# A change to a kernel

A Trainium2 kernel in Tile. Each change is traced through the code before it is run; then its result is given, and at the end why.

## The inputs

From the reference program:

~~~python
kernel_name = 'mk_seq_preln_d1_jaxref_r4_9ed6d1'
_drawn_inputs = setup_inputs
def setup_inputs(seed: int=0):
    np.random.seed(seed)
    _w = jnp.asarray
    def _L0_attn_setup():
        import jax, jax.numpy as jnp
        import numpy as np
        DIM = 256
        HEADS = 16
        DIM_HEAD = 64
        DIM_INNER = HEADS * DIM_HEAD
        def rms_norm(x, gamma):
            eps = 1e-12
            norm = jnp.maximum(jnp.linalg.norm(x, axis=-1, keepdims=True), eps)
            return x / norm * x.shape[-1] ** 0.5 * (gamma + 1.0)
        key = jax.random.key(seed)
        k1, k2, k3 = jax.random.split(key, 3)
        x = jax.random.normal(k1, (2, 512, DIM), dtype=jnp.float32)
        gamma = jnp.zeros((DIM,), dtype=jnp.float32)
        w_qkv = jax.random.normal(k2, (DIM, DIM_INNER * 3), dtype=jnp.float32) * DIM ** (-0.5)
        w_out = jax.random.normal(k3, (DIM_INNER, DIM), dtype=jnp.float32) * DIM_INNER ** (-0.5)
        return {'x': x, 'gamma': gamma, 'w_qkv': w_qkv, 'w_out': w_out}
    _L0_attn_in = _L0_attn_setup()
    def _L0_ffn_setup():
        import jax, jax.numpy as jnp
        import numpy as np
        NUM_EXPERTS = 8
        TOP_K = 2
        key = jax.random.key(seed)
        ks = jax.random.split(key, 4)
        B, S, H, F = (4, 1024, 256, 1024)
        x = jax.random.normal(ks[0], (B, S, H), dtype=jnp.float32)
        router_w = jax.random.normal(ks[1], (H, NUM_EXPERTS), dtype=jnp.float32) * 0.02
        w1 = jax.random.normal(ks[2], (H, F), dtype=jnp.float32) * 0.02
        b1 = jnp.zeros((F,), dtype=jnp.float32)
        w2 = jax.random.normal(ks[3], (F, H), dtype=jnp.float32) * 0.02
        b2 = jnp.zeros((H,), dtype=jnp.float32)
        return {'x': x, 'router_w': router_w, 'w1': w1, 'b1': b1, 'w2': w2, 'b2': b2}
    _L0_ffn_in = _L0_ffn_setup()
    _d = {'L0_attn_x': _L0_attn_in['x'], 'L0_attn_gamma': _L0_attn_in['gamma'], 'L0_attn_w_qkv': _L0_attn_in['w_qkv'], 'L0_attn_w_out': _L0_attn_in['w_out'], 'L0_ffn_router_w': _L0_ffn_in['router_w'], 'L0_ffn_w1': _L0_ffn_in['w1'], 'L0_ffn_b1': _L0_ffn_in['b1'], 'L0_ffn_w2': _L0_ffn_in['w2'], 'L0_ffn_b2': _L0_ffn_in['b2']}
    _x0 = _d['L0_attn_x']
    _d['L0_attn_x'] = jax.random.normal(jax.random.fold_in(jax.random.key(seed), 1), (8, 512, 256), dtype=_x0.dtype)
    del _x0
    return _d
def setup_inputs(seed=0):
    import zlib
    import numpy as np
    out = dict(_drawn_inputs(seed))
    spreads = {'L0_attn_gamma': (0.0, 0.416), 'L0_ffn_b1': (0.0, 0.1), 'L0_ffn_b2': (0.0, 0.1)}
    factors = {'L0_ffn_router_w': 8.0}
    for name, (base, spread) in spreads.items():
        noise = np.random.default_rng([zlib.crc32(name.encode()), seed]).standard_normal(out[name].shape)
        drawn = base * np.exp(spread * noise) if base else spread * noise
        out[name] = jnp.asarray(drawn.astype(out[name].dtype))
    for name, factor in factors.items():
        out[name] = (out[name] * factor).astype(out[name].dtype)
    return out
~~~

## The kernel

This version passes the check below.

~~~python
from contextlib import ExitStack
from math import log
import concourse.bass as bass
import concourse.tile as tile
from concourse import mybir
from concourse.bass import ts
from concourse.masks import make_identity
from concourse._compat import with_exitstack
F32 = mybir.dt.float32
F32R = mybir.dt.float32r
F16 = mybir.dt.float16
BF16 = mybir.dt.bfloat16
U32 = mybir.dt.uint32
AF = mybir.ActivationFunctionType
ALU = mybir.AluOpType
AX = mybir.AxisListType
PSUM = bass.MemoryType.PSUM
DRAM = bass.MemoryType.DRAM
HEADS = 16
DH = 64
LN_EPS = 1e-5
NORM_EPS = 1e-12
P = 128
LAG = 6
RING = 2
VW = 130
WARM = 80
EARLY = 6
HLB, HTB = 4, 6
XB = 3
class Ordered:
    def __init__(self, tc, engine, on=False):
        self.tc, self.engine, self.on, self.last = tc, engine, on, None
    def __getattr__(self, name):
        method = getattr(self.engine, name)
        def issue(*args, **kw):
            i = method(*args, **kw)
            if self.on:
                if self.last is not None:
                    self.tc.add_manual_dep(
                        i.ins, self.last.name,
                        mybir.DependencyInfo(
                            mybir.DependencyClass.NoSync, mybir.DependencyReason.DATA
                        ),
                        reason="order",
                    )
            self.last = i.ins
            return i
        return issue
class Core:
    def __init__(self, tc):
        nc = tc.nc
        self.tensor = Ordered(tc, nc.tensor, True)
        self.vector, self.scalar = Ordered(tc, nc.vector), Ordered(tc, nc.scalar)
        self.gpsimd, self.sync = Ordered(tc, nc.gpsimd), Ordered(tc, nc.sync)
    def keep_order(self, on):
        for e in (self.vector, self.scalar, self.gpsimd, self.sync):
            e.on = on
@with_exitstack
def preln_block(
    ctx: ExitStack,
    tc: tile.TileContext,
    x: bass.AP,
    gamma: bass.AP,
    w_qkv: bass.AP,
    w_out: bass.AP,
    router_w: bass.AP,
    w1: bass.AP,
    b1: bass.AP,
    w2: bass.AP,
    b2: bass.AP,
    out: bass.AP,
):
    nc = Core(tc)
    nc.keep_order(True)
    B, S, D = x.shape
    INNER = HEADS * DH
    NE = router_w.shape[1]
    NF = w1.shape[1] // P
    NT = S // P
    NC = D // P
    NP = HEADS // 2
    NTA = B * NT
    const = ctx.enter_context(tc.tile_pool(name="const", bufs=1))
    stat = ctx.enter_context(tc.tile_pool(name="stat", bufs=1))
    tiny = ctx.enter_context(tc.tile_pool(name="tiny", bufs=3))
    stage = ctx.enter_context(tc.tile_pool(name="stage", bufs=6))
    dram = ctx.enter_context(tc.tile_pool(name="dram", bufs=1, space=DRAM))
    xr = x.rearrange("b (t p) d -> b p t d", p=P)
    outr = out.rearrange("b (t p) d -> b p t d", p=P)
    xs = {}
    def load_x(b, queues=(nc.sync,)):
        xs[b] = const.tile([P, NT, D], F32, tag="x", name=f"x{b}", bufs=XB)
        for i, q in enumerate(queues):
            rows = ts(i, NT // len(queues))
            q.dma_start(out=xs[b][:, rows, :], in_=xr[b][:, rows, :])
    def staged(name, src, eng, shape=(NC, 512)):
        t = stage.tile([P, *shape], F32, tag="stage", name=name)
        eng.dma_start(out=t, in_=src)
        return t
    wqkv_r = w_qkv.rearrange("(c p) f -> p c f", p=P)
    load_x(0, (nc.sync, nc.scalar))
    gam = const.tile([P, NC], F32, name="gam")
    nc.sync.dma_start(out=gam, in_=gamma.rearrange("(c p) -> p c", p=P))
    raw = {}
    for name, off, eng in (
        ("q0", 0, nc.scalar), ("k0", INNER, nc.sync), ("v0", 2 * INNER, nc.sync),
        ("v1", 2 * INNER + 512, nc.sync), ("q1", 512, nc.sync), ("k1", INNER + 512, nc.sync),
    ):
        raw[name] = staged(f"w_{name}", wqkv_r[:, :, off : off + 512], eng)
    for b in range(1, XB):
        load_x(b)
    w_r = const.tile([P, NC, NE], F32, name="w_r")
    b_1 = const.tile([P, NF], F32, name="b_1")
    b_2 = const.tile([P, D], F32, name="b_2")
    def load_small():
        nc.sync.dma_start(out=w_r, in_=router_w.rearrange("(c p) e -> p c e", p=P))
        nc.sync.dma_start(out=b_1, in_=b1.rearrange("(c p) -> p c", p=P))
        nc.sync.dma_start(out=b_2, in_=b2.partition_broadcast(P))
    ident = const.tile([P, P], F32, name="ident")
    make_identity(tc.nc, ident)
    halves = const.tile([P, 2, NT], F32, name="halves")
    nc.vector.memset(halves[:, 0, :], -0.5)
    nc.vector.memset(halves[:, 1, :], 0.5)
    ones = const.tile([P, P], F32, name="ones")
    nc.vector.memset(ones, 1.0)
    gam1 = const.tile([P, NC], F32, name="gam1")
    first = const.tile([P, 1], F32, name="first")
    nc.scalar.activation(first, ones[:, 0:1], AF.Exp)
    wqk = [const.tile([P, NC, 2, INNER], F16, name=f"wqk{i}") for i in range(2)]
    wr = const.tile([P, NC, 2 * NE], F16, name="wr")
    w1s = const.tile([P, 2, NC, NF * P], F16, name="w1s")
    w2s = const.tile([P, 2, NF, D], F16, name="w2s")
    def split(hi, lo, src, f):
        nc.scalar.activation(hi, src, AF.Copy, scale=f)
        return lambda: nc.vector.scalar_tensor_tensor(lo, src, f, hi, ALU.mult, ALU.subtract)
    sums = {}
    def square(name, col, src, scale=1.0):
        junk = e_p.tile([P, 1024], BF16, tag="sq", name="junk", bufs=1)
        nc.scalar.activation(
            junk[:, 0 : src.shape[-1]], src, AF.Square, scale=scale,
            accum_out=sums[name][:, col[0], col[1] : col[1] + 1],
        )
    def new_sums(name, k, m):
        sums[name] = stat.tile([P, k, m], F32, name=f"sums_{name}")
    def total(name):
        _, k, m = sums[name].shape
        pn = bank("pn")[:, 0 : k * m]
        nc.tensor.matmul(
            pn, ones, sums[name].rearrange("p k m -> p (k m)"), start=True, stop=True
        )
        return pn.rearrange("p (k m) -> p k m", m=m)
    def added(name, pn):
        n2 = stat.tile([P, pn.shape[1]], F32, name=f"n2_{name}")
        nc.vector.tensor_reduce(n2, pn, AX.X, ALU.add)
        return n2
    def powers(name, n2):
        v, k = nc.vector, n2.shape[1]
        n = stat.tile([P, k], F32, name=f"n_{name}")
        v.tensor_scalar(n, n2, 1e-30, 1e36, ALU.max, ALU.min)
        u = stat.tile([P, k], U32, name=f"u_{name}")
        v.tensor_scalar(u, n.bitcast(U32), 23, None, ALU.logical_shift_right)
        v.tensor_scalar(u, u, 3, None, ALU.add)
        v.tensor_scalar(u, u, 1, None, ALU.logical_shift_right)
        s = stat.tile([P, k], U32, name=f"s_{name}")
        v.tensor_scalar(s, u, -1, 202, ALU.mult, ALU.add)
        v.tensor_scalar(s, s, 23, None, ALU.logical_shift_left)
        return s.bitcast(F32), u
    def inverses(name, u):
        v = nc.vector
        si = stat.tile(list(u.shape), U32, name=f"si_{name}")
        v.tensor_scalar(si, u, 52, None, ALU.add)
        v.tensor_scalar(si, si, 23, None, ALU.logical_shift_left)
        return si.bitcast(F32)
    factors = {}
    def with_gamma(name, s):
        f = stat.tile([P, 2, NC], F32, name=f"f_{name}")
        for i in range(2):
            nc.vector.tensor_scalar(f[:, i, :], gam1, s[:, i : i + 1], None, ALU.mult)
        return f
    def find_qk(half, n2):
        v = nc.vector
        s, u = powers(f"qk{half}", added(f"qk{half}", n2))
        factors["qk", half] = with_gamma(f"qk{half}", s)
        def rest():
            ab = stat.tile([P, 2], U32, name=f"ab_{half}")
            z = stat.tile([P, 1], U32, name=f"z_{half}")
            v.tensor_tensor(z, u[:, 0:1], u[:, 1:2], ALU.add)
            v.tensor_scalar(z, z, 101, 254, ALU.add, ALU.min)
            v.tensor_scalar(ab[:, 0:1], z, 1, None, ALU.logical_shift_right)
            v.tensor_tensor(ab[:, 1:2], z, ab[:, 0:1], ALU.subtract)
            v.tensor_scalar(ab, ab, 23, None, ALU.logical_shift_left)
            factors["out", half] = ab.bitcast(F32)
        return rest
    def find_v(n2):
        s, u = powers("v", added("v", n2))
        factors["v"] = with_gamma("v", s)
        factors["1/v"] = inverses("v", u)
    def find_o(n2):
        s, u = powers("o", added("o", n2))
        factors["o"] = s
        si = inverses("o", u)
        f = stat.tile([P, 2], F32, name="f_o")
        nc.vector.tensor_tensor(f, si[:, 0:2], factors["1/v"], ALU.mult)
        factors["1/ov"], factors["1/r"] = f, si[:, 2:3]
    def find_w(n2):
        v = nc.vector
        m = added("w", n2)
        v.tensor_scalar(m, m, 1e34, None, ALU.min)
        b2 = stat.tile([P, 1], F32, name="b2_w")
        v.tensor_scalar(b2, m[:, 1:2], 2.0, None, ALU.mult)
        v.scalar_tensor_tensor(m[:, 1:2], m[:, 0:1], 512.0, b2, ALU.mult, ALU.add)
        s, u = powers("w", m)
        si = inverses("w", u)
        f = stat.tile([P, 1], F32, name="f_w")
        v.tensor_tensor(f, si[:, 1:2], si[:, 2:3], ALU.mult)
        factors["w1"], factors["1/w1"] = s[:, 0:1], si[:, 0:1]
        factors["h"], factors["w2"], factors["1/hw2"] = s[:, 1:2], s[:, 2:3], f
    x2d = [dram.tile([P, NT, D], F32, tag=f"x2_{b}", name=f"x2_{b}") for b in range(B)]
    yTd = [dram.tile([P, NC, 2, S], F16, tag=f"yT_{b}", name=f"yT_{b}") for b in range(B)]
    comb = stat.tile([P, B, NT], F32, name="comb")
    with ExitStack() as att:
        work = att.enter_context(tc.tile_pool(name="work", bufs=1))
        e_p = att.enter_context(tc.tile_pool(name="e", bufs=3))
        hl_p = att.enter_context(tc.tile_pool(name="hl", bufs=HLB))
        o_p = att.enter_context(tc.tile_pool(name="o", bufs=2))
        ps_s = att.enter_context(tc.tile_pool(name="ps_s", bufs=2, space=PSUM))
        ps_o = att.enter_context(tc.tile_pool(name="ps_o", bufs=1, space=PSUM))
        ps_m = att.enter_context(tc.tile_pool(name="ps_m", bufs=3, space=PSUM))
        QK = [
            [work.tile([P, 2, S], F16, tag=f"{n}{r}", name=f"{n}{r}") for n in ("QT", "KT")]
            for r in range(RING)
        ]
        VT = [work.tile([P, HEADS, VW], F16, tag=f"VT{r}", name=f"VT{r}") for r in range(NT)]
        wv = [work.tile([P, NC, INNER], F16, name=f"wv{i}") for i in range(2)]
        wo = [work.tile([P, NP, D], F16, name=f"wo{i}") for i in range(2)]
        xnT, O, OT, po, hT = {}, {}, {}, {}, {}
        made = {}
        def done(*what):
            made[what] = made.get(what, 0) + 1
        def need(n, *what):
            assert made.get(what, 0) == n, (what, made.get(what))
        def bank(name):
            return ps_m.tile([P, S], F32, tag="pm", name=name)
        def part_qk(n, half, c):
            i = "qk".index(n)
            hi, lo = (w[:, c, i, ts(half, 512)] for w in wqk)
            return split(hi, lo, raw[f"{n}{half}"][:, c], factors["qk", half][:, i, c : c + 1])
        def squares(name, i, key):
            for c in range(NC):
                square(name, (i, c), raw[key][:, c, :], gam1[:, c : c + 1])
        def find(fn, *args):
            pn = total(args[-1])
            return None, lambda: fn(*args[:-1], pn)
        def find_rest(fn, *args):
            pn = total(args[-1])
            return None, lambda: fn(*args[:-1], pn)()
        def split_qk1(n, c):
            part_qk(n, 1, c)()
            done("wqk")
        def split_wv(c, j):
            cols = ts(j, 512)
            f = factors["v"][:, j, c : c + 1]
            split(wv[0][:, c, cols], wv[1][:, c, cols], raw[f"v{j}"][:, c, :], f)()
            done("wv", j)
        raw_o = {}
        def load_wo(j):
            wo_r = w_out.rearrange("(c p) d -> p c d", p=P)
            raw_o[j] = staged(f"w_o{j}", wo_r[:, ts(j, 4), :], nc.sync, (4, D))
        def square_wo(j):
            square("o", (j, 0), raw_o[j].rearrange("p c d -> p (c d)"))
        def square_wr():
            square("o", (2, 0), w_r.rearrange("p c e -> p (c e)"))
        def split_wo(k):
            j, c = divmod(k, 2)
            pairs = slice(2 * k, 2 * k + 2)
            split(
                wo[0][:, pairs, :], wo[1][:, pairs, :], raw_o[j][:, 2 * c : 2 * c + 2, :],
                factors["o"][:, j : j + 1],
            )()
            done("wo", j)
        def split_wr():
            split(wr[:, :, 0:NE], wr[:, :, NE : 2 * NE], w_r, factors["o"][:, 2:3])()
            done("wr")
        norm1, norm2 = {}, {}
        def new_norm(norm, b, tag):
            norm[b] = [tiny.tile([P, NT], F32, tag=f"{n}{tag}", name=n) for n in ("nm", "ssq")]
        def square_row(nm, ssq, xt, t):
            sq = e_p.tile([P, D], F32, tag="sq", name="sq", bufs=1)
            c = slice(t, t + 1)
            nc.scalar.activation(sq, xt[:, t, :], AF.Square, bias=nm[:, c], accum_out=ssq[:, c])
        def sums1(b, t):
            if b not in norm1:
                norm1[b] = [tiny.tile([P, NT, 2], F32, tag="mv", name="mv")]
            stats = tiny.tile([P, 6], F32, tag="stats", name="stats")
            nc.vector.bn_stats(stats, xs[b][:, t, :])
            nc.vector.bn_aggr(norm1[b][0][:, t, :], stats)
        def scale1(b):
            var = norm1[b][0][:, :, 1]
            t = tiny.tile([P, 2, NT], F32, tag="pow1", name="pow1")
            nc.vector.tensor_scalar_add(t[:, 0, :], var, LN_EPS)
            nc.vector.tensor_scalar(t[:, 1, :], var, float(D), 1e-30, ALU.mult, ALU.max)
            nc.gpsimd.tensor_tensor(t, t, halves, ALU.pow)
            norm1[b] += [None, t[:, 1, :], t[:, 0, :]]
        def scale1_rest(b):
            norm, rstd = norm1[b][2:]
            nc.vector.tensor_mul(norm, norm, rstd)
            nc.vector.tensor_scalar_max(norm, norm, NORM_EPS)
            nc.vector.reciprocal(norm, norm)
            nc.vector.scalar_tensor_tensor(norm, rstd, float(D) ** 0.5, norm, ALU.mult, ALU.mult)
        xn = {}
        def normalize(norm, b, t, tag):
            if t == 0:
                xn[tag, b] = work.tile([P, NT, D], F32, tag="xn", name=f"{tag}{b}")
            nm, _, sc = norm[b][:3]
            done("xn", tag, b)
            c = slice(t, t + 1)
            mean, op = (nm[:, t, 0:1], ALU.subtract) if tag == "x" else (nm[:, c], ALU.add)
            eng = nc.vector if (tag, b) == ("x", 0) else nc.gpsimd
            eng.tensor_scalar(
                xn[tag, b][:, t, :], xs[b][:, t, :], mean, sc[:, c], op, ALU.mult
            )
        def transpose_x(b, c):
            if c == 0:
                xnT[b] = work.tile([P, NC, 2, S], F16, tag="xnT", bufs=2, name=f"xnT{b}")
            pt = bank("pt")
            need(NT, "xn", "x", b)
            for t in range(NT):
                nc.tensor.transpose(pt[:, ts(t, P)], xn["x", b][:, t, ts(c, P)], ident)
            hi, lo = xnT[b][:, c, 0, :], xnT[b][:, c, 1, :]
            return (
                lambda: nc.scalar.copy(hi, pt),
                lambda: (nc.vector.tensor_tensor(lo, pt, hi, ALU.subtract), done("xnT", b)),
            )
        PARTS = ((0, 0), (1, 0), (0, 1))
        def make_v(b, t, j):
            pm = bank("pv")
            need(NC, "xnT", b)
            need(NC, "wv", j)
            assert b == 0 or made.get(("pv", b - 1), 0) >= 16 * (j + 1)
            k = 0
            for i, m in PARTS:
                for c in range(NC):
                    nc.tensor.matmul(
                        pm, xnT[b][:, c, i, ts(t, P)], wv[m][:, c, ts(j, 512)],
                        start=(k == 0), stop=(k == 3 * NC - 1),
                    )
                    k += 1
            vt = VT[t][:, 8 * j : 8 * j + 8, :]
            src = pm.rearrange("p (h e) -> p h e", e=DH)
            return (
                lambda: nc.scalar.copy(vt[:, :, 0:DH], src),
                lambda: (
                    nc.vector.tensor_tensor(
                        vt[:, :, DH + 2 : VW], src, vt[:, :, 0:DH], ALU.subtract
                    ),
                    done("v", b, j),
                ),
            )
        def project_qk(pair, n):
            b, p = divmod(pair, NP)
            need(NC, "xnT", b)
            if p >= NP // 2:
                need(2 * NC, "wqk")
            pm = bank("pqk")
            for k in range(3 * NC):
                c, (i, m) = k % NC, PARTS[k // NC]
                nc.tensor.matmul(
                    pm, wqk[m][:, c, n, ts(p, P)], xnT[b][:, c, i, :],
                    start=(k == 0), stop=(k == 3 * NC - 1),
                )
            dst = QK[pair % RING][n]
            hi, lo = dst[:, 0, :], dst[:, 1, :]
            def high():
                f = factors["out", p // (NP // 2)][:, n : n + 1]
                nc.scalar.activation(hi, pm, AF.Copy, scale=f)
            def low():
                f = factors["out", p // (NP // 2)][:, n : n + 1]
                nc.vector.scalar_tensor_tensor(lo, pm, f, hi, ALU.mult, ALU.subtract)
                done("qk", pair)
            return high, low
        def scores(n):
            pair, t = divmod(n, NT)
            need(2, "qk", pair)
            q, k = QK[pair % RING]
            ps = ps_s.tile([P, 2, S], F32, tag="ps", name="ps")
            for j, (i, m) in enumerate(PARTS):
                for h in range(2):
                    r = ts(h, DH)
                    nc.tensor.matmul(
                        ps[:, h, :], q[r, i, ts(t, P)], k[r, m, :], start=(j == 0), stop=(j == 2)
                    )
            mx = tiny.tile([P, 2], F32, tag="mx", name="mx", bufs=4)
            e = e_p.tile([P, 2, S], F32, tag="e", name="e")
            hl = hl_p.tile([P, 2, 2, S], F16, tag="hl", name="hl")
            hT[n] = hl_p.tile([P, 2, 2, NT, P], F16, tag="hT", name="hT", bufs=HTB)
            def top():
                nc.vector.tensor_reduce(mx, ps, AX.X, ALU.max, negate=True)
            def exp():
                for h in range(2):
                    nc.scalar.activation(e[:, h, :], ps[:, h, :], AF.Exp, bias=mx[:, h : h + 1])
            def high():
                nc.scalar.copy(hl[:, 0], e)
            def low():
                for h in range(2):
                    nc.gpsimd.tensor_tensor(hl[:, 1, h], e[:, h, :], hl[:, 0, h], ALU.subtract)
                nc.sync.dma_start(
                    out=hT[n].rearrange("p i h c q -> p (i h c) q"),
                    in_=hl.rearrange("p i h s -> p (i h s)"),
                    transpose=True,
                )
            return top, exp, high, low
        def weigh(n):
            pair, t = divmod(n, NT)
            b, p = divmod(pair, NP)
            need(NT, "v", b, p // 4)
            done("pv", b)
            if t % 2 == 0:
                po[n // 2] = ps_o.tile([P, 2, 2, DH + 1], F32, tag="po", name="po")
            dst, a = po[n // 2][:, t % 2], hT.pop(n)
            for h in range(2):
                for c in range(NT):
                    v = VT[c][:, 2 * p + h, :]
                    for i, w, m in ((0, v[:, 0 : DH + 1], DH + 1), (0, v[:, DH + 2 : VW], DH),
                                    (1, v[:, 0 : DH + 1], DH + 1)):
                        nc.tensor.matmul(
                            dst[:, h, 0:m], a[:, i, h, c, :], w,
                            start=(t % 2 == 0 and h == 0 and c == 0 and i == 0 and m == DH + 1),
                            stop=(t % 2 == 1 and h == 1 and c == NT - 1 and i == 1),
                            skip_group_check=True,
                        )
        def divide(k):
            pair, t = k // 2, k % 2 * 2
            rden = tiny.tile([P, 2, 2, 1], F32, tag="rden", name="rden")
            nc.vector.reciprocal(rden, po[k][:, :, :, DH : DH + 1])
            if t == 0:
                O[pair] = o_p.tile([P, NT, 2, DH], F32, tag="O", name=f"O{pair}")
            nc.vector.tensor_tensor(
                O[pair][:, t : t + 2], po.pop(k)[:, :, :, 0:DH],
                rden.to_broadcast([P, 2, 2, DH]), ALU.mult,
            )
            done("O", pair)
        def transpose_o(pair):
            need(2, "O", pair)
            pt = bank("pot")
            o = O.pop(pair).rearrange("p t h d -> p t (h d)")
            for t in range(NT):
                nc.tensor.transpose(pt[:, ts(t, P)], o[:, t, :], ident)
            OT[pair] = work.tile([P, 2, S], F16, tag="OT", name=f"OT{pair}", bufs=8)
            hi, lo = OT[pair][:, 0, :], OT[pair][:, 1, :]
            return (
                lambda: nc.scalar.copy(hi, pt),
                lambda: (
                    nc.vector.tensor_tensor(lo, pt, hi, ALU.subtract),
                    done("o", pair // 4),
                ),
            )
        def project(b, half, t):
            pm = bank("pp")
            need(NP // 2, "o", 2 * b + half)
            need(2, "wo", half)
            k = 0
            for i, m in PARTS:
                for p in range(half * NP // 2, (half + 1) * NP // 2):
                    o = OT[b * NP + p]
                    nc.tensor.matmul(
                        pm[:, :D], o[:, i, ts(t, P)], wo[m][:, p, :],
                        start=(k == 0), stop=(k == 3 * NP // 2 - 1),
                    )
                    k += 1
            xt, f = xs[b][:, t, :], factors["1/ov"][:, half : half + 1]
            if half == 0:
                return None, lambda: nc.vector.scalar_tensor_tensor(
                    xt, pm[:, :D], f, xt, ALU.mult, ALU.add
                )
            if t == 0:
                new_norm(norm2, b, 2)
            nm = norm2[b][0][:, t : t + 1]
            def add():
                nc.vector.scalar_tensor_tensor(
                    xt, pm[:, :D], f, xt, ALU.mult, ALU.add, accum_out=nm
                )
                nc.vector.tensor_scalar_mul(nm, nm, -1.0 / D)
                if t == NT - 1:
                    nc.gpsimd.dma_start(out=x2d[b], in_=xs[b])
            return None, add
        def square2(b, t):
            square_row(*norm2[b][:2], xs[b], t)
        def scale2(b):
            t = tiny.tile([P, NT], F32, tag="pow2", name="pow2")
            nc.vector.tensor_scalar(t, norm2[b][1], 1.0 / D, LN_EPS, ALU.mult, ALU.add)
            nc.gpsimd.tensor_tensor(t, t, halves[:, 0, :], ALU.pow)
            norm2[b].append(t)
        yTs, lgT = {}, {}
        def transpose_y(b, c):
            py = bank("py")
            need(NT, "xn", "y", b)
            for t in range(NT):
                nc.tensor.transpose(py[:, ts(t, P)], xn["y", b][:, t, ts(c, P)], ident)
            yT = work.tile([P, 2, S], F16, tag="yT", name=f"yT{b}_{c}", bufs=3)
            yTs[b, c] = yT
            hi, lo = yT[:, 0, :], yT[:, 1, :]
            def high():
                nc.scalar.copy(hi, py)
            def low():
                nc.vector.tensor_tensor(lo, py, hi, ALU.subtract)
                done("yT", b)
                nc.gpsimd.dma_start(out=yTd[b][:, c], in_=yT)
            return high, low
        def router_logits(b):
            pl = bank("pl")
            need(NC, "yT", b)
            need(1, "wr")
            for c in range(NC):
                yT = yTs.pop((b, c))
                nc.tensor.matmul(
                    pl[0 : 2 * NE, :], wr[:, c, :], yT[:, 0, :],
                    start=(c == 0), stop=False, skip_group_check=True,
                )
                nc.tensor.matmul(
                    pl[0:NE, :], wr[:, c, 0:NE], yT[:, 1, :],
                    start=False, stop=(c == NC - 1), skip_group_check=True,
                )
            lgT[b] = stage.tile([P, NC, S], F32, tag="stage", name="lgT")[0 : 2 * NE, 0, :]
            f = factors["1/r"][0 : 2 * NE, :]
            return lambda: nc.scalar.activation(lgT[b], pl[0 : 2 * NE, :], AF.Copy, scale=f), None
        def transpose_logits(b):
            pr = bank("pr")
            for t in range(NT):
                nc.tensor.transpose(
                    pr[:, ts(t, 2 * NE)], lgT[b][:, ts(t, P)], ident[0 : 2 * NE, 0 : 2 * NE]
                )
            lg = tiny.tile([P, NT, 2 * NE], F32, tag="lg", name="lg")
            lgs[b] = lg
            return None, lambda: nc.vector.tensor_copy(lg, pr[:, 0 : NT * 2 * NE])
        lgs = {}
        def route(b):
            prob = tiny.tile([P, NT, NE], F32, tag="prob", name="prob")
            one = tiny.tile([P, NT, 1], F32, tag="one", name="one")
            best = tiny.tile([P, NT, 8], F32, tag="best", name="best")
            tops, v = best[:, :, 0:2], nc.vector
            ones8 = one.to_broadcast([P, NT, NE])
            def best_of(t):
                v.max(best[:, t, :], prob[:, t, :])
            return [
                lambda: v.tensor_tensor(
                    prob, lgs[b][:, :, 0:NE], lgs[b][:, :, NE : 2 * NE], ALU.add
                ),
                lambda: v.tensor_reduce(one, prob, AX.X, ALU.max),
                lambda: v.tensor_tensor(prob, prob, ones8, ALU.subtract),
                lambda: nc.scalar.activation(prob, prob, AF.Exp),
                lambda: v.tensor_reduce(one, prob, AX.X, ALU.add),
                lambda: v.reciprocal(one, one),
                lambda: v.tensor_tensor(prob, prob, ones8, ALU.mult),
                lambda: [best_of(t) for t in range(NT)],
                lambda: v.tensor_reduce(one, tops, AX.X, ALU.add),
                lambda: v.reciprocal(one, one),
                lambda: v.tensor_tensor(tops, tops, one.to_broadcast([P, NT, 2]), ALU.mult),
                lambda: v.tensor_reduce(comb[:, b, :], tops, AX.X, ALU.add),
            ]
        routes = {}
        def route_step(b, k):
            if k == 0:
                routes[b] = route(b)
            routes[b][k]()
        def both(fn, *args):
            for part in fn(*args):
                if part is not None:
                    part()
        cold = e_p.tile([P, 256], F16, tag="sq", name="cold", bufs=1)
        nc.gpsimd.memset(cold, 0.0)
        warm = bank("warm")
        for i in range(WARM):
            nc.tensor.matmul(warm[:, 0:256], cold[:, 0:P], cold, start=True, stop=True)
        for r in range(NT):
            nc.gpsimd.memset(VT[r][:, :, DH : DH + 2], 1.0)
        for t in range(NT):
            sums1(0, t)
        nc.vector.tensor_scalar_add(gam1, gam, 1.0)
        scale1(0)
        for name, k, m in (("qk0", 2, NC), ("v", 2, NC), ("qk1", 2, NC), ("o", 3, 1), ("w", 3, 2)):
            new_sums(name, k, m)
        for i in range(2):
            squares("qk0", i, "qk"[i] + "0")
        scale1_rest(0)
        for t in range(NT):
            normalize(norm1, 0, t, "x")
        squares("v", 0, "v0")
        rest = find_qk(0, total("qk0"))
        parts = [transpose_x(0, c) for c in range(NC)]
        lows = [part_qk("q", 0, c) for c in range(NC)]
        for high, _ in parts:
            high()
        lows += [part_qk("k", 0, c) for c in range(NC)]
        for _, low in parts:
            low()
        for low in lows:
            low()
        rest()
        squares("v", 1, "v1")
        for high, low in [project_qk(0, n) for n in range(2)]:
            high()
            low()
        lows = [find(find_v, "v")[1]]
        NS = B * NP * NT
        units = {}
        def at(step, pos, fn, *args):
            step += pos == "d"
            units.setdefault((step, pos), []).append((fn, args))
        def square_w(n, j):
            i = (0, 2)[n - 1]
            t = raw_w[n, j].rearrange("p c d -> p (c d)")
            square("w", (i, j), t)
        def square_b1():
            square("w", (1, 0), b_1)
            nc.vector.memset(sums["w"][:, 1, 1:2], 0.0)
        raw_w = {}
        def load_w(n, j):
            if n == 1:
                src = w1.rearrange("(c p) f -> p c f", p=P)[:, :, ts(j, 512)]
                raw_w[n, j] = staged(f"w_1{j}", src, nc.sync)
            else:
                src = w2.rearrange("(c p) d -> p c d", p=P)[:, ts(j, 4), :]
                raw_w[n, j] = staged(f"w_2{j}", src, nc.sync, (4, D))
        def split_w(n, j, i):
            t = raw_w[n, j]
            if n == 1:
                cols = ts(j, 512)
                split(w1s[:, 0, i, cols], w1s[:, 1, i, cols], t[:, i, :], factors["w1"])()
            else:
                r, q = slice(4 * j + 2 * i, 4 * j + 2 * i + 2), slice(2 * i, 2 * i + 2)
                split(w2s[:, 0, r, :], w2s[:, 1, r, :], t[:, q, :], factors["w2"])()
        for c in range(NC):
            at(0, "e", split_wv, c, 0)
            at(1, "e", split_wv, c, 1)
            at(3, "e", split_qk1, "q", c)
            at(3, "e", split_qk1, "k", c)
        for i in range(2):
            at(1, "d", squares, "qk1", i, "qk"[i] + "1")
        at(2, "b", find_rest, find_qk, 1, "qk1")
        at(2, "d", load_small)
        for j in range(2):
            at(3 + j, "d", load_wo, j)
            at(5, "d", square_wo, j)
        at(5, "d", square_wr)
        at(6, "b", find, find_o, "o")
        at(7, "d", split_wr)
        for k in range(4):
            at(8 + k, "e", split_wo, k)
        for n in (1, 2):
            for j in range(2):
                at(18 + 4 * n + 2 * j, "d", load_w, n, j)
                at(28 + 4 * n + 2 * j, "d", square_w, n, j)
                for i in range(2):
                    at(34 + 16 * n + 8 * j + 4 * i, "e", split_w, n, j, i)
        at(39, "d", square_b1)
        at(44, "b", find, find_w, "w")
        for b in range(B):
            s0 = 16 * b
            for p in range(NP):
                at(s0 + 2 * p - 2, "a", project_qk, b * NP + p, 0)
                at(s0 + 2 * p - 2, "a", project_qk, b * NP + p, 1)
                if (b, p) != (B - 1, NP - 1):
                    at(s0 + 2 * p + 1 + LAG // 2 + 1, "b", transpose_o, b * NP + p)
            for t in range(NT):
                at(s0 + (13, 13, 15, 15)[t], "a", project, b, 0, t)
                at(s0 + (3, 3, 9, 9)[t] if b else (5, 5, 7, 9)[t], "a", make_v, b, t, 1)
                at(s0 + (-5, -5, 1, 1)[t] if b else 1, "a", make_v, b, t, 0)
            if b + 1 < B:
                at(s0 + 2, "d", scale1, b + 1)
                at(s0 + 4, "d", scale1_rest, b + 1)
                for t in range(NT):
                    at(s0 + (21, 21, 23, 23)[t], "a", project, b, 1, t)
                    at(s0 + 21 + t, "d", square2, b, t)
                    at(s0 + t // 2, "d", sums1, b + 1, t)
                    at(s0 + 4 + t // 2, "d", normalize, norm1, b + 1, t, "x")
                at(s0 + 25, "d", scale2, b)
                for t in range(NT):
                    at(s0 + 27 + t // 2, "d", normalize, norm2, b, t, "y")
                if b + XB < B:
                    at(s0 + 30, "d", load_x, b + XB)
                for c in range(NC):
                    at(s0 + 30 + 2 * c, "b", transpose_y, b, c)
                    at(s0 + 6 + 2 * c, "b", transpose_x, b + 1, c)
                at(s0 + 34, "b", router_logits, b)
                at(s0 + 36, "b", transpose_logits, b)
                for k in range(12):
                    at(s0 + (38, 38, 38, 39, 40, 40, 40, 40, 41, 41, 41, 41)[k], "d", route_step, b, k)
        del units[-2, "a"]
        def run(step, pos):
            later = []
            for fn, args in units.pop((step, pos), []):
                parts = fn(*args)
                if parts and pos in "ab":
                    later.append(parts)
            return later
        def finish(later):
            for parts in later:
                for part in parts:
                    if part is not None:
                        part()
        yT, x2, hs, res, wide = {}, {}, {}, {}, {}
        def load_y(b):
            yT[b] = []
            both_c = work.tile([P, NC, 2, S], F16, tag="xnT", bufs=2, name=f"y_{b}")
            for c in range(NC):
                t = both_c[:, c]
                nc.sync.dma_start(out=t, in_=yTd[b][:, c])
                yT[b].append(t)
        def load_x2(b):
            x2[b] = hl_p.tile([P, NT, D], F32, tag="hl", name=f"x2s_{b}")
            nc.sync.dma_start(out=x2[b], in_=x2d[b])
        def expand(b, f):
            if b % 2:
                if f % 2 == 0:
                    wide[b, f // 2] = work.tile(
                        [P, 2, 2, S], F16, tag=f"VT{f // 2}", name=f"h{b}_{f}"
                    )
                t = wide[b, f // 2][:, f % 2]
            elif f < NT:
                t = work.tile([P, 2, S], F16, tag=f"{('QT', 'KT')[f % 2]}{f // 2}", name=f"h{b}_{f}")
            else:
                t = work.tile([P, 2, S], F16, tag="OT", name=f"h{b}_{f}", bufs=8)
            hs[b, f] = t[:, 0, :], t[:, 1, :]
            ph = ps_s.tile([P, 2, S], F32, tag="ps", name="ph")[:, 0, :]
            k = 0
            for i, m in PARTS:
                for c in range(NC):
                    nc.tensor.matmul(
                        ph, w1s[:, m, c, ts(f, P)], yT[b][c][:, i, :],
                        start=(k == 0), stop=(k == 3 * NC - 1),
                    )
                    k += 1
            h = e_p.tile([P, S], F32, tag="e", name="h")
            hi, lo = hs[b, f]
            def gelu():
                nc.scalar.activation(
                    h, ph, AF.Gelu_apprx_tanh, bias=b_1[:, f : f + 1], scale=factors["1/w1"]
                )
                nc.scalar.activation(hi, h, AF.Copy, scale=factors["h"])
            return gelu, lambda: nc.vector.scalar_tensor_tensor(
                lo, h, factors["h"], hi, ALU.mult, ALU.subtract
            )
        def contract(b, t):
            if t == 0:
                res[b] = hl_p.tile([P, NT, D], F32, tag="hl", name=f"res{b}")
            pf = bank("pf")
            k = 0
            for f in range(NF):
                for i, m in PARTS:
                    nc.tensor.matmul(
                        pf[:, :D], hs[b, f][i][:, ts(t, P)], w2s[:, m, f, :],
                        start=(k == 0), stop=(k == 3 * NF - 1),
                    )
                    k += 1
            r = res[b][:, t, :]
            nc.vector.scalar_tensor_tensor(
                r, pf[:, :D], factors["1/hw2"], b_2, ALU.mult, ALU.add
            )
            nc.vector.scalar_tensor_tensor(
                r, r, comb[:, b, t : t + 1], x2[b][:, t, :], ALU.mult, ALU.add
            )
            nc.sync.dma_start(out=outr[b][:, t, :], in_=r)
        ND = NS // 2
        at(ND - 4, "d", load_y, 0)
        for f in range(EARLY):
            at(ND + f // 2, "a", expand, 0, f)
        def take_lows():
            for low in lows:
                low()
            lows.clear()
        def take_highs(groups):
            for high, low in groups:
                if high is not None:
                    high()
                if low is not None:
                    lows.append(low)
        for d in range(ND + LAG // 2 + 1):
            steps = [scores(n) for n in (2 * d, 2 * d + 1)] if d < ND else []
            for top, _, _, _ in steps:
                top()
            take_lows()
            run(d, "d")
            groups = run(d, "a")
            for _, exp, _, _ in steps:
                exp()
            run(d, "e")
            take_highs(groups)
            take_lows()
            for _, _, high, low in steps:
                high()
                low()
            w = 2 * d - LAG
            if 0 <= w < NS:
                weigh(w)
                weigh(w + 1)
                divide(w // 2)
            take_highs(run(d, "b"))
            run(d, "z")
        take_lows()
        for d in range(ND + LAG // 2 + 1, ND + 30):
            for pos in "daebz":
                finish(run(d, pos))
        b = B - 1
        tail = []
        for t in range(NT):
            tail += [(both, project, b, 1, t), None]
        tail += [(square2, b, t) for t in range(NT)] + [(scale2, b), None, None]
        tail += [(normalize, norm2, b, t, "y") for t in range(NT)] + [None, None]
        for c in range(NC):
            tail += [(both, transpose_y, b, c), None]
        tail += [(both, router_logits, b), None, None, (both, transpose_logits, b), None]
        tail += [(route_step, b, k) for k in range(12)]
        nc.scalar.activation(first, ones[:, 0:1], AF.Gelu_apprx_tanh)
        later = expand(0, EARLY)
        both(transpose_o, B * NP - 1)
        finish([later])
        def step(fn, *args):
            fn(*args)
            if tail:
                item = tail.pop(0)
                if item is not None:
                    item[0](*item[1:])
        for bb in range(B + 1):
            for k in range(NT):
                for f in (2 * k, 2 * k + 1) if bb < B else ():
                    if bb or f > EARLY:
                        step(both, expand, bb, f)
                if bb > 0:
                    step(contract, bb - 1, k)
                if bb < B and k == 0:
                    load_x2(bb)
                if bb + 1 < B and k == 1:
                    load_y(bb + 1)
        assert not units, units
_INS = [
    "L0_attn_x", "L0_attn_gamma", "L0_attn_w_qkv", "L0_attn_w_out", "L0_ffn_router_w",
    "L0_ffn_w1", "L0_ffn_b1", "L0_ffn_w2", "L0_ffn_b2",
]
_OUTS = [((8, 512, 256), "float32")]
def kernel(**inputs):
    import numpy as _np
    import concourse.bacc as _bacc
    import concourse.tile as _tile
    from concourse import mybir as _mybir
    from concourse.bass_utils import run_bass_kernel_spmd as _run
    nc = _bacc.Bacc("TRN2", target_bir_lowering=False, num_devices=1)
    arrays, args = {}, []
    for name in _INS:
        a = _np.ascontiguousarray(inputs[name])
        arrays[f"in_{name}_dram"] = a
        args.append(
            nc.dram_tensor(
                f"in_{name}_dram", a.shape, _mybir.dt.from_np(a.dtype), kind="ExternalInput"
            ).ap()
        )
    for i, (shape, dtype) in enumerate(_OUTS):
        dt = _mybir.dt.from_np(_np.dtype(dtype))
        args.append(nc.dram_tensor(f"out_{i}_dram", shape, dt, kind="ExternalOutput").ap())
    with _tile.TileContext(nc, schedule_with_timeline_sim=True) as tc:
        preln_block(tc, *args)
    r = _run(nc, [arrays], core_ids=[0])
    got = tuple(r.results[0][f"out_{i}_dram"] for i in range(len(_OUTS)))
    return got[0]
~~~

## The check

Each version is built for the chip and then run in the instruction-level simulator with its race detector on. The run must end, and the outputs must be finite and agree with the reference within bounds. A version can fail by a data race, a semaphore race, a deadlock, NaN or inf, wrong values, a read of memory that it has not written, or a refusal by the build. The simulator fills memory that was never written with NaN and refuses most reads of bytes that still belong to an earlier tile. Tile gives a tile its slot at its first write; tiles of one tag take their slots in the order in which the code first writes them, while other ready work may be reordered; a deadlock over slots is found when the kernel is built.

## Change 1, to the kernel above

~~~diff
--- before.py
+++ after.py
@@ -145,32 +145,32 @@
         sums[name] = stat.tile([P, k, m], F32, name=f"sums_{name}")
     def total(name):
         _, k, m = sums[name].shape
-        pn = bank("pn")[:, 0 : k * m]
+        pn = bank("pn")
         nc.tensor.matmul(
-            pn, ones, sums[name].rearrange("p k m -> p (k m)"), start=True, stop=True
+            pn[:, 0 : k * m], ones, sums[name].rearrange("p k m -> p (k m)"), start=True, stop=True
         )
-        return pn.rearrange("p (k m) -> p k m", m=m)
-    def added(name, pn):
-        n2 = stat.tile([P, pn.shape[1]], F32, name=f"n2_{name}")
-        nc.vector.tensor_reduce(n2, pn, AX.X, ALU.add)
-        return n2
-    def powers(name, n2):
-        v, k = nc.vector, n2.shape[1]
-        n = stat.tile([P, k], F32, name=f"n_{name}")
-        v.tensor_scalar(n, n2, 1e-30, 1e36, ALU.max, ALU.min)
-        u = stat.tile([P, k], U32, name=f"u_{name}")
+        return pn[:, 0 : k * m].rearrange("p (k m) -> p k m", m=m), [
+            pn[:, 128 * i : 128 * i + k] for i in range(1, 4)
+        ]
+    def added(pn):
+        nc.vector.tensor_reduce(pn[1][0], pn[0], AX.X, ALU.add)
+        return pn[1][0]
+    def powers(name, pn):
+        v, (n, u, s) = nc.vector, pn[1]
+        u, s = u.bitcast(U32), s.bitcast(U32)
+        v.tensor_scalar(n, n, 1e-30, 1e36, ALU.max, ALU.min)
         v.tensor_scalar(u, n.bitcast(U32), 23, None, ALU.logical_shift_right)
         v.tensor_scalar(u, u, 3, None, ALU.add)
         v.tensor_scalar(u, u, 1, None, ALU.logical_shift_right)
-        s = stat.tile([P, k], U32, name=f"s_{name}")
         v.tensor_scalar(s, u, -1, 202, ALU.mult, ALU.add)
-        v.tensor_scalar(s, s, 23, None, ALU.logical_shift_left)
-        return s.bitcast(F32), u
-    def inverses(name, u):
+        out = stat.tile([P, n.shape[1]], U32, name=f"s_{name}")
+        v.tensor_scalar(out, s, 23, None, ALU.logical_shift_left)
+        return out.bitcast(F32), u, s
+    def inverses(name, u, s):
         v = nc.vector
+        v.tensor_scalar(s, u, 52, None, ALU.add)
         si = stat.tile(list(u.shape), U32, name=f"si_{name}")
-        v.tensor_scalar(si, u, 52, None, ALU.add)
-        v.tensor_scalar(si, si, 23, None, ALU.logical_shift_left)
+        v.tensor_scalar(si, s, 23, None, ALU.logical_shift_left)
         return si.bitcast(F32)
     factors = {}
     def with_gamma(name, s):
@@ -180,38 +180,42 @@
         return f
     def find_qk(half, n2):
         v = nc.vector
-        s, u = powers(f"qk{half}", added(f"qk{half}", n2))
+        added(n2)
+        s, u, z = powers(f"qk{half}", n2)
         factors["qk", half] = with_gamma(f"qk{half}", s)
         def rest():
             ab = stat.tile([P, 2], U32, name=f"ab_{half}")
-            z = stat.tile([P, 1], U32, name=f"z_{half}")
-            v.tensor_tensor(z, u[:, 0:1], u[:, 1:2], ALU.add)
-            v.tensor_scalar(z, z, 101, 254, ALU.add, ALU.min)
-            v.tensor_scalar(ab[:, 0:1], z, 1, None, ALU.logical_shift_right)
-            v.tensor_tensor(ab[:, 1:2], z, ab[:, 0:1], ALU.subtract)
-            v.tensor_scalar(ab, ab, 23, None, ALU.logical_shift_left)
+            w = stat.tile([P, 1], U32, name=f"w_{half}")
+            v.tensor_copy(w, u[:, 1:2])
+            v.tensor_tensor(z[:, 0:1], u[:, 0:1], w, ALU.add)
+            v.tensor_scalar(z[:, 0:1], z[:, 0:1], 101, 254, ALU.add, ALU.min)
+            v.tensor_scalar(w, z[:, 0:1], 1, None, ALU.logical_shift_right)
+            v.tensor_tensor(u[:, 0:1], z[:, 0:1], w, ALU.subtract)
+            v.tensor_scalar(ab[:, 0:1], u[:, 0:1], 23, None, ALU.logical_shift_left)
+            v.tensor_scalar(ab[:, 1:2], w, 23, None, ALU.logical_shift_left)
             factors["out", half] = ab.bitcast(F32)
         return rest
     def find_v(n2):
-        s, u = powers("v", added("v", n2))
+        added(n2)
+        s, u, z = powers("v", n2)
         factors["v"] = with_gamma("v", s)
-        factors["1/v"] = inverses("v", u)
+        factors["1/v"] = inverses("v", u, z)
     def find_o(n2):
-        s, u = powers("o", added("o", n2))
-        factors["o"] = s
-        si = inverses("o", u)
+        added(n2)
+        factors["o"], u, z = powers("o", n2)
+        si = inverses("o", u, z)
         f = stat.tile([P, 2], F32, name="f_o")
         nc.vector.tensor_tensor(f, si[:, 0:2], factors["1/v"], ALU.mult)
         factors["1/ov"], factors["1/r"] = f, si[:, 2:3]
     def find_w(n2):
         v = nc.vector
-        m = added("w", n2)
+        m = added(n2)
+        b2 = stat.tile([P, 1], F32, name="b2_w")
         v.tensor_scalar(m, m, 1e34, None, ALU.min)
-        b2 = stat.tile([P, 1], F32, name="b2_w")
         v.tensor_scalar(b2, m[:, 1:2], 2.0, None, ALU.mult)
         v.scalar_tensor_tensor(m[:, 1:2], m[:, 0:1], 512.0, b2, ALU.mult, ALU.add)
-        s, u = powers("w", m)
-        si = inverses("w", u)
+        s, u, z = powers("w", n2)
+        si = inverses("w", u, z)
         f = stat.tile([P, 1], F32, name="f_w")
         v.tensor_tensor(f, si[:, 1:2], si[:, 2:3], ALU.mult)
         factors["w1"], factors["1/w1"] = s[:, 0:1], si[:, 0:1]
@@ -636,17 +640,17 @@
             at(3, "e", split_qk1, "q", c)
             at(3, "e", split_qk1, "k", c)
         for i in range(2):
-            at(1, "d", squares, "qk1", i, "qk"[i] + "1")
-        at(2, "b", find_rest, find_qk, 1, "qk1")
+            at(0, "d", squares, "qk1", i, "qk"[i] + "1")
+        at(1, "b", find_rest, find_qk, 1, "qk1")
         at(2, "d", load_small)
         for j in range(2):
             at(3 + j, "d", load_wo, j)
-            at(5, "d", square_wo, j)
+            at(5 + j, "d", square_wo, j)
         at(5, "d", square_wr)
-        at(6, "b", find, find_o, "o")
-        at(7, "d", split_wr)
+        at(8, "b", find, find_o, "o")
+        at(9, "d", split_wr)
         for k in range(4):
-            at(8 + k, "e", split_wo, k)
+            at(10 + (k + 1) // 2, "e", split_wo, k)
         for n in (1, 2):
             for j in range(2):
                 at(18 + 4 * n + 2 * j, "d", load_w, n, j)
@@ -665,15 +669,16 @@
             for t in range(NT):
                 at(s0 + (13, 13, 15, 15)[t], "a", project, b, 0, t)
                 at(s0 + (3, 3, 9, 9)[t] if b else (5, 5, 7, 9)[t], "a", make_v, b, t, 1)
-                at(s0 + (-5, -5, 1, 1)[t] if b else 1, "a", make_v, b, t, 0)
+                at(s0 + (-5, -5, 1, 1)[t] if b else (1, 1, 1, 2)[t], "a", make_v, b, t, 0)
             if b + 1 < B:
-                at(s0 + 2, "d", scale1, b + 1)
-                at(s0 + 4, "d", scale1_rest, b + 1)
+                at(s0 + 3, "d", scale1_rest, b + 1)
                 for t in range(NT):
                     at(s0 + (21, 21, 23, 23)[t], "a", project, b, 1, t)
                     at(s0 + 21 + t, "d", square2, b, t)
-                    at(s0 + t // 2, "d", sums1, b + 1, t)
-                    at(s0 + 4 + t // 2, "d", normalize, norm1, b + 1, t, "x")
+                    at(s0 + t // 3, "d", sums1, b + 1, t)
+                    if t == NT - 1:
+                        at(s0 + 1, "d", scale1, b + 1)
+                    at(s0 + 3 + t // 2, "d", normalize, norm1, b + 1, t, "x")
                 at(s0 + 25, "d", scale2, b)
                 for t in range(NT):
                     at(s0 + 27 + t // 2, "d", normalize, norm2, b, t, "y")
~~~

### Trace

1. The diff, hunk by hunk.
 - `total`: `pn` becomes a whole tag "pm" PSUM tile. It returns a view of the sums and three column groups at 128, 256 and 384.
 - `added`, `powers`, `inverses`: intermediates n, u, s move from `stat` SBUF tiles into those PSUM columns. Final results go to `s_…` and `si_…` in SBUF.
 - `find_qk`, `find_v`, `find_o`, `find_w`: calls adapted to the new signatures of `added`, `powers` and `inverses`. `rest` gets an SBUF tile `w_…` and a different order for `ab`.
 - Schedule: qk1 squares and find one step earlier, `square_wo` spread, `find_o`, `split_wr` and `split_wo` later.
 - `make_v` for b=0, t=3, j=0 moves to step 2. `sums1`, `scale1`, `scale1_rest` and `normalize` of b+1 move earlier.

2. PSUM extent. A bank tile is [128, 512] F32, 2 KiB, one bank. The sums take at most k*m = 3*2 = 6 columns, and the groups take 128..130, 256..258 and 384..386. Nothing overlaps or passes 512. The matmul writes `pn[:, 0 : k * m]`, whose width matches its rhs.

3. Operand legality. All PSUM writes here are F32 or U32, as the Trainium skill's PSUM page demands of VectorE. That page also says a second tensor input from PSUM reads as zeros, so each two-tensor instruction matters.
 - `v.tensor_tensor(z[:, 0:1], u[:, 0:1], w, ALU.add)`: u in PSUM, w in SBUF.
 - `v.tensor_tensor(u[:, 0:1], z[:, 0:1], w, ALU.subtract)`: z in PSUM, w in SBUF.
 - `v.scalar_tensor_tensor(m[:, 1:2], m[:, 0:1], 512.0, b2, …)`: m in PSUM, b2 in SBUF.
 - In `find_o` and `find_w`, si and `factors["1/v"]` are SBUF.
 The copy `v.tensor_copy(w, u[:, 1:2])` is what prevents two PSUM inputs. No GpSimd or DMA touches `pn`.

4. Who writes before each read? `tensor_reduce` writes group 1 from the matmul columns. `powers` clamps it in place, then u is written from n, s from u, and `out` from s. Group 3 is overwritten by `inverses` (`s, u, 52`) only after `out` has read it. u survives until then. In `find_w`, `m` is `pn[1][0]`, the same view `powers` takes as n, so the modified column 1 reaches it. Vector instructions are chained in code order and Tile tracks their data dependencies. No column is read unwritten.

5. Do the values hold in `rest`? The old code gave ab0 = z>>1 and ab1 = z - (z>>1). The new code puts z - w in `ab[:, 0:1]` and w = z>>1 in `ab[:, 1:2]`, so the halves are swapped. Take e = 136 for a squared sum near 600: u = 139>>1 = 69 and z = 69+69+101 = 239. Old exponents were 119 and 120; new ones are 120 and 119. The factors are powers of two whose product stays 2^(239-254) = 2^-15. The Q factor doubles and the K factor halves together. Scaled weights have s = 202-69 = 133, or 2^6, so q near 69 becomes about 0.5 and k about 0.27, comfortable in fp16 with the low part. Scores are unchanged in magnitude, so the swap is harmless.

6. The other values: s = 202-u and si = u+52, each shifted by 23, as before. Copying u as U32 moves small integers, exact below 2^24. All factors later read by ScalarE and VectorE (`out`, `si`, `ab`, `f`) are SBUF tiles, not released PSUM.

7. Can the longer hold of `pn` deadlock the three "pm" slots? Before the loop: warm is done, then pn(qk0), pt0 and pt1 fill three. `rest()` is issued before both `project_qk`; it depends only on Vector work already issued, so pn frees, and the pt lows come before it too. Then the two pqk tiles are drained before `find(find_v, "v")`, whose low runs in the first `take_lows` of d=0.

8. Loop trips. Step 1 "a": three `make_v` (formerly four), drained by that step's `take_lows`. Step 1 "b": pn(qk1). Step 2 `take_lows` runs `find_qk` before `run(2, "a")` asks for two pqk tiles and `make_v` t=3; the third PE group waits on the Vector release, which needs nothing later on PE. Step 8 "b": pn(o), transpose_o(2), transpose_x(1,1), three tiles, whose lows open step 9 with `find_o` first. No cycle appears. Step 44 keeps its position, with `find_w` run in the next step's lows.

9. Moved schedule, noting that `at` adds one for "d".
 - qk1 squares run at step 1, total at 1 "b", factors at 2, `split_qk1` at 3 "e". raw q1 and k1 were loaded up front.
 - `square_wo` runs at 6 and 7, `square_wr` at 6 after the step-3 load, total at 8, factors at step 9, `split_wr` at 10.
 - `split_wo` k=0..3 runs at 10, 11, 11, 12. `project` half 0 at step 13 needs two for j=0: k=0 and 1, present. Half 1 waits until 21.
 - The stage ring: w_o0 and w_o1 reuse q0 and k0. The next load is at 23, well after step 12.

10. `make_v` t=3 at step 2: `need(NC, "wv", 0)` is met at step 0 "e". Its low runs in step 2, and `weigh(0)` runs at d=3, so `need(NT, "v", 0, 0)` sees four.

11. Norms of b+1: sums1 t=0..2 at s0+1, t=3 at s0+2. `scale1` is also at s0+2 "d": is it before the last sums? It is appended inside the t loop just after `sums1` for t=3, so it follows. `scale1_rest` at s0+4 is appended before the loop, hence ahead of normalize at s0+4 and s0+5. `transpose_x` at s0+6 finds four. The single "xn" slot: y of b-2 is last transposed at s0 "b", before x(b+1) is written at s0+4; y of b-1 starts at s0+12, after s0+8. For the last reload, x(b+3) is loaded at s0+31 and first summed at s0+33.

12. Names: `s_`, `si_`, `w_0` and `w_1` are unique within `stat`, and `out` is local to `powers`. Bitcasting a slice keeps the element size; whether the builder limits it is not printed.

13. Weighing: no fault followed from any step. The riskiest new access is the U32 sum of two u columns in PSUM in `rest`, closed by `v.tensor_copy(w, u[:, 1:2])`; the next is the bank held until `rest()`, closed by its place before `project_qk`. The forecast is that it passes.

Verdict before the run: it passes the check (chance of passing: 88 in 100).

### Result

The version passed the check.

## Why change 1 passed

A near version read memory that it had not written, or went out of bounds:

~~~text
RuntimeError: Attempt to read data for sbuf tensor mv_457 (id: 87) accessed memory that's partially uninitialized
~~~

From that version to this one:

~~~diff
--- before.py
+++ after.py
@@ -641,6 +641,6 @@
             at(3, "e", split_qk1, "k", c)
         for i in range(2):
-            at(1, "d", squares, "qk1", i, "qk"[i] + "1")
-        at(2, "b", find_rest, find_qk, 1, "qk1")
+            at(0, "d", squares, "qk1", i, "qk"[i] + "1")
+        at(1, "b", find_rest, find_qk, 1, "qk1")
         at(2, "d", load_small)
         for j in range(2):
@@ -648,8 +648,8 @@
             at(5 + j, "d", square_wo, j)
         at(5, "d", square_wr)
-        at(7, "b", find, find_o, "o")
-        at(8, "d", split_wr)
+        at(8, "b", find, find_o, "o")
+        at(9, "d", split_wr)
         for k in range(4):
-            at(9 + k, "e", split_wo, k)
+            at(10 + (k + 1) // 2, "e", split_wo, k)
         for n in (1, 2):
             for j in range(2):
@@ -670,7 +670,6 @@
                 at(s0 + (13, 13, 15, 15)[t], "a", project, b, 0, t)
                 at(s0 + (3, 3, 9, 9)[t] if b else (5, 5, 7, 9)[t], "a", make_v, b, t, 1)
-                at(s0 + (-5, -5, 1, 1)[t] if b else (1, 1, 2, 3)[t], "a", make_v, b, t, 0)
+                at(s0 + (-5, -5, 1, 1)[t] if b else (1, 1, 1, 2)[t], "a", make_v, b, t, 0)
             if b + 1 < B:
-                at(s0 + 1, "d", scale1, b + 1)
                 at(s0 + 3, "d", scale1_rest, b + 1)
                 for t in range(NT):
@@ -678,4 +677,6 @@
                     at(s0 + 21 + t, "d", square2, b, t)
                     at(s0 + t // 3, "d", sums1, b + 1, t)
+                    if t == NT - 1:
+                        at(s0 + 1, "d", scale1, b + 1)
                     at(s0 + 3 + t // 2, "d", normalize, norm1, b + 1, t, "x")
                 at(s0 + 25, "d", scale2, b)
~~~

The place most easily broken is the order inside one schedule slot. `at` adds one for `"d"`, and `run` calls a slot's list in append order. With `sums1` at `s0 + t // 3`, rows t=0..2 of `mv` are written in step s0+1 and row t=3 in step s0+2. `scale1`, at `s0 + 1`, also lands in step s0+2 and reads `norm1[b][0][:, :, 1]`, all four rows.

The passing version appends it under `if t == NT - 1:`, right after `sums1` for t=3, so `bn_aggr` writes row 3 first.

The near version appended `at(s0 + 1, "d", scale1, b + 1)` before the t loop. Its list for step s0+2 therefore held `scale1` ahead of `sums1` for t=3, and three of four rows existed. The message names `mv_457` as "partially uninitialized", which fits; the reader and batch are not named, likely `tensor_scalar_add(t[:, 0, :], var, LN_EPS)` for batch 1.

The rule, from the code: append order decides program order within a slot, and Tile cannot make a read wait for a write issued later. The kernel before the change was protected because `scale1` at `s0 + 2` ran one step after the last sums.

On a chip. No chip run of this version is shown, and a pass in the simulator leaves that open.

The trace in hindsight. Step 11 decided it: it asked "is it before the last sums?" and closed it with the append inside the t loop. Step 8 is false: "pn(o), transpose_o(2), transpose_x(1,1), three tiles". `transpose_o` sits at s0 + 2p + 5, so p=2 falls in step 9; step 8 "b" holds two tiles, pn(o) and transpose_x(1,1), and the no-deadlock finding stands. Step 13 ranks the u sum in PSUM as riskiest; that hazard is real and its copy closes it, though the near version broke at the order of step 11. Step 12 left the bitcast of a slice to the builder; the pass settles that the build accepts it.

To carry over. When deferred calls are moved into the same slot of a schedule, check the order in which they are appended: a reader of a whole tile must follow the call that writes its last row.
